# A change to a kernel

A Trainium2 kernel in raw Bass. Each change is traced through the code before it is run; then its result is given, and at the end why.

## The inputs

From the reference program:

~~~python
kernel_name = 'mk_macaron_d2_jaxref_r8_c8ab09'
~~~

The reference program's inputs, by name, type and shape:

~~~text
L0_attn_x: float32 [32, 256, 128]
L0_attn_Wqkv_w: float32 [384, 128]
L0_attn_Wqkv_b: float32 [384]
L0_attn_gn_w: float32 [128]
L0_attn_gn_b: float32 [128]
L0_attn_out_w: float32 [128, 128]
L0_attn_out_b: float32 [128]
L0_ffn_gate_w: float32 [8, 128]
L0_ffn_gate_b: float32 [8]
L0_ffn_w1: float32 [8, 256, 128]
L0_ffn_b1: float32 [8, 256]
L0_ffn_w3: float32 [8, 256, 128]
L0_ffn_b3: float32 [8, 256]
L0_ffn_w2: float32 [8, 128, 128]
L0_ffn_b2: float32 [8, 128]
L0_ffn_sw1: float32 [256, 128]
L0_ffn_sb1: float32 [256]
L0_ffn_sw3: float32 [256, 128]
L0_ffn_sb3: float32 [256]
L0_ffn_sw2: float32 [128, 128]
L0_ffn_sb2: float32 [128]
L1_attn_norm_w: float32 [128]
L1_attn_Wq: float32 [128, 128]
L1_attn_Wk: float32 [128, 128]
L1_attn_Wv: float32 [128, 128]
L1_attn_Wbeta: float32 [8, 128]
L1_attn_bbeta: float32 [8]
L1_attn_Wig: float32 [8, 128]
L1_attn_big: float32 [8]
L1_attn_Wog: float32 [8, 128]
L1_attn_bog: float32 [8]
L1_attn_Wout: float32 [128, 128]
L1_attn_bout: float32 [128]
L1_ffn_Wg: float32 [8, 128]
L1_ffn_ln_scale: float32 [8, 128]
L1_ffn_ln_bias: float32 [8, 128]
L1_ffn_W1: float32 [8, 128, 32]
L1_ffn_b1: float32 [8, 32]
L1_ffn_W2: float32 [8, 32, 128]
L1_ffn_b2: float32 [8, 128]
~~~

## The kernel

This version passes the check below. Parts that the changes do not touch are left out, as marked.

~~~python
from contextlib import ExitStack
import numpy as np
import concourse.bass as bass
from concourse import mybir
F32 = mybir.dt.float32
BF16 = mybir.dt.bfloat16
ALU = mybir.AluOpType
ACT = mybir.ActivationFunctionType
AX = mybir.AxisListType
P = 128
D = 128
T = 4
N = T * P
BATCH_TILES = 2
NB = T // BATCH_TILES
E = 8
NE = E + 1
F = 128
LIMIT, ALPHA = 7.0, 1.702
NH1, DH1 = 8, 16
EPS = 1e-5
RMS_EPS = 1e-6
Z_LEAST = -43.0
class Op:
    def __init__(self, stream, engine, emit, waits):
        self.stream, self.engine, self.emit, self.waits = stream, engine, emit, waits
        self.needed, self.ordinal = False, None
        self.fenced = False
        self.own_semaphore = False
class LastRound:
    def __init__(self, stream, engine):
        self.stream, self.engine = stream, engine
ENGINES = ("sync", "tensor", "vector", "scalar", "gpsimd")
class Stream:
    def __init__(self, name):
        self.name, self.steps = name, [[]]
    def step(self):
        self.steps.append([])
    def put(self, engine, emit, *waits):
        op = Op(self.name, engine, emit, [w for w in waits if w is not None])
        for w in op.waits:
            if isinstance(w, Op):
                w.needed = True
        self.steps[-1].append(op)
        return op
    def pe(self, emit, *waits):
        return self.put("tensor", emit, *waits)
    def dve(self, emit, *waits):
        return self.put("vector", emit, *waits)
    def act(self, emit, *waits):
        return self.put("scalar", emit, *waits)
    def pool(self, emit, *waits):
        return self.put("gpsimd", emit, *waits)
    def sp(self, emit, *waits):
        return self.put("sync", emit, *waits)
    def last(self, *engines):
        return [LastRound(self.name, e) for e in engines]
class Buf:
    def __init__(self, ap, free):
        self.ap, self.free = ap, list(free)
def build(nc, dram, x_in, out):
    chunks = x_in.shape[0] // N
    rounds = chunks // 2
    x_v = x_in.rearrange("(c t p) d -> c p t d", t=T, p=P)
    out_v = out.rearrange("(c t p) d -> c p t d", t=T, p=P)
    with ExitStack() as ctx:
        def sb(name, shape, dt=F32):
            return ctx.enter_context(nc.sbuf_tensor(name, shape, dt))
        const = {}
        staged = ("sel", "sel1", "later")
        for name, ap in dram.items():
            if name not in staged:
                const[name] = sb("w_" + name, list(ap.shape), ap.dtype)
        for name in ("sel", "nsel", "sel1", "later", "ident_b"):
            shape = dram[{"nsel": "sel", "ident_b": "ident"}.get(name, name)].shape
            const[name] = sb("w_" + name, list(shape), BF16)
        w13, w2, b13, b2s = const["w13"], const["w2"], const["b13"], const["b2s"]
        f1_w1s = sb("f1_w1s", [P, E * 32])
        f1_b1s = sb("f1_b1s", [P, 2])
        f1_b2p = sb("f1_b2p", [E, 3, D], BF16)
        f1_b2r = sb("f1_b2r", [E, 2, D])
        a1_wqkv = sb("a1_wqkv", [P, 3 * D])
        a1_wg = sb("a1_wg", [P, 3 * NH1])
        half_neg = sb("half_neg", [P, T])
        fence = ctx.enter_context(nc.semaphore("fence"))
        load_sem = ctx.enter_context(nc.semaphore("weights_loaded"))
        setup_dve = ctx.enter_context(nc.semaphore("setup_vector"))
        setup_pe = ctx.enter_context(nc.semaphore("setup_tensor"))
        n_loads = len(dram)
        streams = []
        for si, sn in enumerate("ab"):
            s = Stream(sn)
            s.index = si
            s.sems = {e: ctx.enter_context(nc.semaphore(f"{e}_{sn}")) for e in ENGINES}
            s.store_sem = ctx.enter_context(nc.semaphore(f"stored_{sn}"))
            s.banks = [ctx.enter_context(nc.psum_tensor(f"bank{k}_{sn}", [P, N], F32)) for k in range(4)]
            def tile(name, shape, dt=F32, sn=sn):
                return sb(f"{name}_{sn}", shape, dt)
            s.x_load = tile("x_load", [P, T, D])
            s.x = tile("x", [P, T, D])
            s.x_bias = tile("x_bias", [P, T, D])
            s.x_store = tile("x_store", [P, T, D])
            s.xn = tile("xn", [P, T, D])
            s.xt = tile("xt", [P, N])
            s.stats = tile("stats", [P, T, 6])
            s.mv = tile("mv", [P, T, 2])
            s.ve = tile("ve", [P, T])
            s.rstd = tile("rstd", [P, T])
            s.small = {k: tile(k, [P, T, E]) for k in
                       ("lg", "ex", "sc", "bi", "ge", "oh1", "b2_", "oh2", "oh", "cw", "r1_", "r2_")}
            s.red = {k: tile(k, [P, T]) for k in ("mx", "sm", "rc", "m1", "i1", "m2", "i2")}
            s.cw9 = tile("cw9", [P, T, NE])
            s.cw3 = tile("cw3", [P, T, 3, E], BF16)
            s.cwt = tile("cwt", [NE, N])
            s.cwt3 = tile("cwt3", [3 * E, N], BF16)
            arena = s.arena = tile("arena", [P, 12, N])
            def piece(i, n=1, t=None, arena=arena):
                ap = arena[:, i:i + n, :].rearrange("p a n -> p (a n)")
                return ap.rearrange("p (t d) -> p t d", t=t) if t else ap
            s.ffn = {k: [piece(i), piece(i + 1)] for k, i in
                     (("tg", 0), ("tl", 2), ("hg", 4), ("hl", 6), ("gs", 8), ("am", 10))}
            s.kv = piece(0, 2, T)
            s.qt = piece(2)
            s.kvm = tile("kvm", [P, NB, D])
            s.ctxn = piece(3)
            s.gn = {k: tile("gn_" + k, [P, NB]) for k in ("mean", "dev", "vv", "ve", "r", "sc", "t", "bi")}
            s.gst = tile("gst", [P, NB, 6])
            s.gmv = tile("gmv", [P, NB, 2])
            s.mask = tile("mask", [P, T, E], BF16)
            s.maskt = tile("maskt", [E, N], BF16)
            s.z = tile("z", [P, T, 3 * NH1])
            s.zc = tile("zc", [P, T, 3 * NH1])
            s.ez = tile("ez", [P, T, 3 * NH1])
            s.e1 = tile("e1", [P, T, 3 * NH1])
            s.lnf = tile("lnf", [P, T, NH1])
            s.gio = tile("gio", [P, T, 2 * NH1])
            s.lc = tile("lc", [P, T, NH1])
            s.lrest = tile("lrest", [P, T, NH1])
            s.ec = tile("ec", [P, T, NH1])
            s.es = tile("es", [P, T, NH1])
            s.lc3 = tile("lc3", [P, T, 3, NH1], BF16)
            s.lct3 = tile("lct3", [3 * NH1, N], BF16)
            s.qk = piece(0, 2, T)
            s.v = piece(6, 1, T)
            s.rc = piece(2, 2, T)
            s.rs = piece(4, 2, T)
            s.qpar = [tile(f"qpar{i}", [P, T, D]) for i in range(2)]
            s.kg = piece(7, 1, T)
            s.kgs = tile("kgs", [P, NB, D])
            s.qd = tile("qd", [P, NB, D])
            s.kt = piece(0)
            s.qpt = [piece(1), piece(4)]
            s.qdt = tile("qdt", [P, NB, P])
            s.st = tile("st", [P, NB, D])
            s.dec = [piece(8), piece(9)]
            s.att = [piece(10), piece(11)]
            s.yo = piece(2, 1, T)
            s.yot = piece(5)
            record(nc, s, const, dict(f1_w1s=f1_w1s, f1_b1s=f1_b1s, f1_b2p=f1_b2p, a1_wqkv=a1_wqkv,
                                      a1_wg=a1_wg, half_neg=half_neg), x_v, out_v)
            streams.append(s)
        lag = 4
        order = []
        a, b = streams[0].steps, streams[1].steps
        for i in range(len(a) + lag):
            order += a[i] if i < len(a) else []
            order += b[i - lag] if 0 <= i - lag < len(b) else []
        queues = {e: [op for op in order if op.engine == e] for e in ENGINES}
        totals = {}
        for s in streams:
            for e in ENGINES:
                mine = [op for op in queues[e] if op.stream == s.name]
                counted = [op for op in mine if not op.own_semaphore]
                if counted:
                    counted[-1].needed = True
                n = 0
                for op in mine:
                    if op.needed:
                        n += 1
                        op.ordinal = n
                totals[s.name, e] = n
        sems = {(s.name, e): s.sems[e] for s in streams for e in ENGINES}
        def run(engine_name, eng):
            step = 16 if engine_name == "sync" else 1
            for s in streams:
                eng.sem_inc(s.sems[engine_name], 1)
                if engine_name == "scalar":
                    eng.sem_inc(s.store_sem, 1)
            with eng.Fori(0, rounds) as r:
                seen = {}
                for op in queues[engine_name]:
                    for w in op.waits:
                        key = (w.stream, w.engine)
                        k = w.ordinal if isinstance(w, Op) else 0
                        if seen.get(key, -1) >= k:
                            continue
                        seen[key] = k
                        unit = 16 if w.engine == "sync" else 1
                        eng.wait_ge(sems[key], r * (totals[key] * unit) + (k * unit + 1))
                        if op.fenced:
                            eng.sem_inc(fence, 1)
                    ins = op.emit(eng, r)
                    if op.needed:
                        ins.then_inc(sems[op.stream, op.engine], step)
        arena = streams[0].arena
        stage = {
            "sel": arena[0:3 * E, 0:2, :].rearrange("p a (e n) -> p (a e) n", n=P),
            "sel1": arena[0:E, 2, 0:2 * P].rearrange("p (j n) -> p j n", j=2),
            "later": arena[:, 3, 0:P],
        }
        block = ctx.enter_context(nc.Block())
        @block.sync
        def _(eng):
            for name, ap in dram.items():
                eng.dma_start(stage[name] if name in stage else const[name][:], ap).then_inc(load_sem, 16)
            run("sync", eng)
        @block.tensor
        def _(eng):
            eng.wait_ge(load_sem, 16 * n_loads)
            for j in range(2):
                for e in range(4):
                    col = (4 * j + e) * 32
                    ins = eng.matmul(streams[0].banks[0][32 * e:32 * e + 32, j:j + 1],
                                     const["f1_w1"][:, col:col + 32],
                                     const["f1_lnb"][:, 4 * j + e:4 * j + e + 1], start=True, stop=True)
            ins.then_inc(setup_pe, 1)
            eng.wait_ge(setup_dve, 10)
            run("tensor", eng)
        @block.vector
        def _(eng):
            eng.memset(half_neg[:], -0.5).then_inc(setup_dve, 1)
            n = 1
            for s in streams:
                eng.memset(s.cw9[:, :, E:NE], 1.0)
                eng.memset(s.qpar[0][:], 0.0)
                eng.memset(s.qpar[1][:], 0.0)
            eng.wait_ge(load_sem, 16 * n_loads)
            eng.tensor_tensor(f1_w1s[:].rearrange("p (e h) -> p e h", e=E),
                              const["f1_w1"][:].rearrange("p (e h) -> p e h", e=E),
                              const["f1_lns"][:].unsqueeze(2).broadcast_to([P, E, 32]),
                              ALU.mult).then_inc(setup_dve, 1)
            eng.tensor_scalar(a1_wqkv[:], const["a1_wqkv"][:], const["a1_nw"][:], None,
                              ALU.mult).then_inc(setup_dve, 1)
            eng.tensor_scalar(a1_wg[:], const["a1_wg"][:], const["a1_nw"][:], None,
                              ALU.mult).then_inc(setup_dve, 1)
            for name in ("sel", "sel1", "later"):
                eng.tensor_copy(const[name][:], stage[name])
            eng.tensor_copy(const["ident_b"][:], const["ident"][:])
            eng.tensor_scalar(const["nsel"][:], stage["sel"], -1.0, None, ALU.mult)
            n = 4
            eng.tensor_copy(f1_b2p[:, 0, :], const["f1_b2"][:]).then_inc(setup_dve, 1)
            for k in range(2):
                n += 1
                eng.wait_ge(setup_dve, n)
                src = const["f1_b2"][:] if k == 0 else f1_b2r[:, 0, :]
                eng.tensor_tensor(f1_b2r[:, k, :], src, f1_b2p[:, k, :], ALU.subtract).then_inc(setup_dve, 1)
                n += 1
                eng.wait_ge(setup_dve, n)
                eng.tensor_copy(f1_b2p[:, k + 1, :], f1_b2r[:, k, :]).then_inc(setup_dve, 1)
            n += 1
            assert n == 9
            eng.wait_ge(setup_pe, 1)
            eng.tensor_tensor(f1_b1s[:], streams[0].banks[0][:, 0:2], const["f1_b1"][:],
                              ALU.add).then_inc(setup_dve, 1)
            eng.wait_ge(setup_dve, 10)
            run("vector", eng)
        @block.scalar
        def _(eng):
            eng.wait_ge(load_sem, 16 * n_loads)
            eng.wait_ge(setup_dve, 10)
            run("scalar", eng)
            for s in streams:
                eng.wait_ge(s.store_sem, 16 * rounds + 1)
        @block.gpsimd
        def _(eng):
            eng.wait_ge(load_sem, 16 * n_loads)
            eng.wait_ge(setup_dve, 10)
            run("gpsimd", eng)
def record(nc, s, c, w, x_v, out_v):
    ident, ident_b = c["ident"], c["ident_b"]
    prev = s.last("tensor", "vector", "scalar")
    bank = [Buf(b, prev) for b in s.banks]
    H0, H1, Y, M = bank
    def bc(ap, shape):
        return ap.broadcast_to(shape)
    loaded = s.sp(lambda e, r: e.dma_start(s.x_load[:], x_v[r * 2 + s.index]), *s.last("vector", "gpsimd"))
    loaded.fenced = True
    s.step()
    def flat(t):
        return t[:].rearrange("p t d -> p (t d)")
    def norm(x, x_ready, a, b, xt_free):
        for t in range(T):
            op = s.dve(lambda e, r, t=t: e.bn_stats(s.stats[:, t, :], x[:, t, :]), x_ready, *s.last("vector"))
        st = op
        for t in range(T):
            op = s.dve(lambda e, r, t=t: e.bn_aggr(s.mv[:, t, :], s.stats[:, t, :]), st)
            op.fenced = True
        ve = s.dve(lambda e, r: e.tensor_scalar(s.ve[:], s.mv[:, :, 1], a, b, ALU.mult, ALU.add), op)
        rs = s.pool(lambda e, r: e.tensor_tensor(s.rstd[:], s.ve[:], w["half_neg"][:], ALU.pow), ve)
        s.step()
        done = []
        for t in range(T):
            xn = s.dve(lambda e, r, t=t: e.tensor_scalar(s.xn[:, t, :], x[:, t, :], s.mv[:, t, 0:1],
                                                         s.rstd[:, t:t + 1], ALU.subtract, ALU.mult),
                       rs, *s.xn_free)
            done.append(xn)
        for t in range(T):
            tr = s.pe(lambda e, r, t=t: e.transpose(M.ap[:, t * P:(t + 1) * P], s.xn[:, t, :], ident[:]),
                      done[t], *M.free)
        s.xn_free = [tr]
        cp = s.act(lambda e, r: e.copy(s.xt[:], M.ap[:]), tr, *xt_free)
        M.free = [cp]
        s.step()
        return cp, tr
    s.xn_free = s.last("tensor")
    s.xt_free = s.last("tensor")
    def logits(weight, xt_ready):
        for t in range(T):
            op = s.pe(lambda e, r, t=t: e.matmul(M.ap[:, t * E:(t + 1) * E], s.xt[:, t * P:(t + 1) * P],
                                                 weight[:], start=True, stop=True), xt_ready, *M.free)
        return op
    def first_best(src, src_ready, mx, rank, best, onehot):
        w8 = c["w8"][:].unsqueeze(1).broadcast_to([P, T, E])
        k = s.small
        o = s.dve(lambda e, r: e.tensor_reduce(s.red[mx][:], src, AX.X, ALU.max), src_ready)
        o = s.dve(lambda e, r: e.tensor_tensor(k["ge"][:], src, bc(s.red[mx][:].unsqueeze(2), [P, T, E]),
                                               ALU.is_ge), o)
        o = s.dve(lambda e, r: e.tensor_tensor(k["ge"][:], k["ge"][:], w8, ALU.mult), o)
        o = s.dve(lambda e, r: e.tensor_reduce(s.red[rank][:], k["ge"][:], AX.X, ALU.max), o)
        o = s.dve(lambda e, r: e.tensor_tensor(onehot, w8, bc(s.red[rank][:].unsqueeze(2), [P, T, E]),
                                               ALU.is_equal), o)
        return o
    def bf16_parts(src, src_ready, parts, free):
        k = s.small
        o = s.dve(lambda e, r: e.tensor_copy(parts[:, :, 0, :], src), src_ready, *free)
        o = s.dve(lambda e, r: e.tensor_tensor(k["r1_"][:], src, parts[:, :, 0, :], ALU.subtract), o)
        o = s.dve(lambda e, r: e.tensor_copy(parts[:, :, 1, :], k["r1_"][:]), o)
        o = s.dve(lambda e, r: e.tensor_tensor(k["r2_"][:], k["r1_"][:], parts[:, :, 1, :], ALU.subtract), o)
        return s.dve(lambda e, r: e.tensor_copy(parts[:, :, 2, :], k["r2_"][:]), o)
    def ffn0(x, x_ready, x_out, x_out_free):
        xt_ready, _ = norm(x, x_ready, 1.0, EPS, s.xt_free)
        k, red = s.small, s.red
        lg = logits(c["gate"], xt_ready)
        mv = M.ap[:, 0:T * E].rearrange("p (t e) -> p t e", e=E)
        o = s.dve(lambda e, r: e.tensor_reduce(red["mx"][:], mv, AX.X, ALU.max), lg)
        o = s.dve(lambda e, r: e.tensor_tensor(k["lg"][:], mv, bc(red["mx"][:].unsqueeze(2), [P, T, E]),
                                               ALU.subtract), o)
        M.free = [o]
        o = s.act(lambda e, r: e.activation(k["ex"][:], k["lg"][:], ACT.Exp), o)
        s.step()
        o = s.dve(lambda e, r: e.tensor_reduce(red["sm"][:], k["ex"][:], AX.X, ALU.add), o)
        o = s.dve(lambda e, r: e.reciprocal(red["rc"][:], red["sm"][:]), o)
        sc = s.dve(lambda e, r: e.tensor_tensor(k["sc"][:], k["ex"][:],
                                                bc(red["rc"][:].unsqueeze(2), [P, T, E]), ALU.mult), o)
        o = s.dve(lambda e, r: e.tensor_tensor(k["bi"][:], k["sc"][:],
                                               c["gate_b"][:].unsqueeze(1).broadcast_to([P, T, E]),
                                               ALU.add), sc)
        o = first_best(k["bi"][:], o, "m1", "i1", None, k["oh1"][:])
        o = s.dve(lambda e, r: e.scalar_tensor_tensor(k["b2_"][:], k["oh1"][:], -3.0e38, k["bi"][:],
                                                      ALU.mult, ALU.add), o)
        o = first_best(k["b2_"][:], o, "m2", "i2", None, k["oh2"][:])
        o = s.dve(lambda e, r: e.tensor_tensor(k["oh"][:], k["oh1"][:], k["oh2"][:], ALU.add), o)
        cw = s.dve(lambda e, r: e.tensor_tensor(s.cw9[:, :, 0:E], k["sc"][:], k["oh"][:], ALU.mult), o,
                   *s.cw_free)
        parts = bf16_parts(s.cw9[:, :, 0:E], cw, s.cw3, s.cw_free)
        s.step()
        for t in range(T):
            o = s.pe(lambda e, r, t=t: e.transpose(M.ap[0:NE, t * P:(t + 1) * P], s.cw9[:, t, :], ident[:]),
                     cw, *M.free)
        cwt = s.act(lambda e, r: e.copy(s.cwt[:], M.ap[0:NE, :]), o, *s.cwt_free)
        M.free = [cwt]
        mb = M.ap[:].bitcast(BF16)
        for t in range(T):
            o = s.pe(lambda e, r, t=t: e.transpose(mb[0:3 * E, t * P:(t + 1) * P],
                                                   s.cw3[:, t, :, :].rearrange("p k e -> p (k e)"),
                                                   ident_b[:]), parts, *M.free)
        s.cw_free = [o]
        cwt3 = s.act(lambda e, r: e.copy(s.cwt3[:], mb[0:3 * E, 0:N]), o, *s.cwt_free)
        M.free = [cwt3]
        s.step()
        yfirst = [True]
        def half(e_, part, t_buf, h_buf, tfree, hfree):
            m3 = s.pe(lambda e, r: e.matmul(H0.ap[:], w13_(e_, 2 * part), s.xt[:], start=True, stop=True),
                      xt_ready, *H0.free)
            m1 = s.pe(lambda e, r: e.matmul(H1.ap[:], w13_(e_, 2 * part + 1), s.xt[:], start=True, stop=True),
                      *H1.free)
            t = s.act(lambda e, r: e.activation(t_buf[:], H0.ap[:], ACT.Identity,
                                                bias=c["b13"][:, e_, 2 * part:2 * part + 1]), m3, *tfree)
            H0.free = [t]
            h = s.dve(lambda e, r: e.scalar_tensor_tensor(h_buf[:], H1.ap[:],
                                                          c["b13"][:, e_, 2 * part + 1:2 * part + 2],
                                                          t_buf[:], ALU.add, ALU.mult), m1, t, *hfree)
            H1.free = [h]
            return m1, h
        def w13_(e_, part):
            return c["w13"][:, e_, part, :]
        def down(e_, a_buf, ready):
            for t in range(T):
                first = yfirst[0]
                yfirst[0] = False
                o = s.pe(lambda e, r, t=t, first=first: e.matmul(
                    Y.ap[:, t * D:(t + 1) * D], a_buf[:, t * P:(t + 1) * P], c["w2"][:, e_, :],
                    start=first, stop=False, skip_group_check=True), ready, *Y.free)
            return o
        pending = None
        for e_ in range(NE):
# ... lines 407 to 409 left out
            s.use["tg", i] = [h]
            g = s.dve(lambda e, r, hg=hg: e.tensor_scalar(hg[:], hg[:], LIMIT, None, ALU.min), h)
            ga = s.act(lambda e, r, hg=hg, gs=gs: e.activation(gs[:], hg[:], ACT.Gelu_apprx_sigmoid), g,
                       *s.use["gs", i])
            s.use["hg", i] = [ga]
            s.step()
            if pending:
                o = down(*pending)
                s.use["am", 1 - i] = [o]
                s.step()
            m, h = half(e_, 1, tl, hl, s.use["tl", i], s.use["hl", i])
            s.use["tl", i] = [h]
            l = s.dve(lambda e, r, hl=hl: e.tensor_scalar(hl[:], hl[:], LIMIT, -LIMIT, ALU.min, ALU.max), h)
            if e_ < E:
                cb = s.pe(lambda e, r, e_=e_: e.matmul(M.ap[:], c["sel"][:, e_, :], s.cwt3[:], start=True,
# ... lines 425 to 432 left out
            pending = (e_, am, a)
            s.step()
        s.xt_free = [m]
        o = down(*pending)
# ... lines 437 to 444 left out
        Y.free = [res]
        s.step()
        return res
    s.use = {(n, i): s.last("vector", "scalar", "tensor") for n in ("tg", "tl", "hg", "hl", "gs", "am")
             for i in range(2)}
    s.cw_free = s.last("tensor")
    s.cwt_free = s.last("tensor")
    def attn0(x, x_ready):
        xt_ready, tr = norm(x, x_ready, 1.0, EPS, s.xt_free)
# ... lines 454 to 457 left out
        qs = s.act(lambda e, r: e.activation(s.qt[:], M.ap[:], ACT.Identity, bias=c["a0_bq"][:]), q,
                   *s.last("tensor"))
        M.free = [qs]
        kvs = []
        for b, B in enumerate((H0, H1)):
            for j in range(BATCH_TILES):
                t = b * BATCH_TILES + j
# ... lines 465 to 468 left out
            kv = s.dve(lambda e, r, b=b, B=B, bias=bias: e.tensor_tensor(
                s.kv[:, b * BATCH_TILES:(b + 1) * BATCH_TILES, :],
                B.ap[:].rearrange("p (j n) -> p j n", j=BATCH_TILES), bias, ALU.add), o, *s.last("tensor"))
            B.free = [kv]
            kvs.append(kv)
        s.xt_free = [o]
        s.step()
        for b in range(NB):
            for j in range(BATCH_TILES):
# ... lines 478 to 489 left out
        ctx_ready = o
        s.step()
        g = s.gn
        for b in range(NB):
            o = s.dve(lambda e, r, b=b: e.bn_stats(s.gst[:, b, :], M.ap[:, b * 256:(b + 1) * 256]), ctx_ready)
        st = o
        for b in range(NB):
            o = s.dve(lambda e, r, b=b: e.bn_aggr(s.gmv[:, b, :], s.gst[:, b, :]), st)
            o.fenced = True
        gm = s.pe(lambda e, r: e.matmul(Y.ap[:, 0:NB], c["avg4"][:], s.gmv[:, :, 0], start=True, stop=True),
# ... lines 500 to 509 left out
        o = s.pool(lambda e, r: e.tensor_tensor(g["r"][:], g["ve"][:], w["half_neg"][:, 0:NB], ALU.pow), o)
        s.step()
        sc = s.dve(lambda e, r: e.tensor_scalar(g["sc"][:], g["r"][:], c["a0_gnw"][:], None, ALU.mult), o)
        o = s.dve(lambda e, r: e.tensor_tensor(g["t"][:], g["mean"][:], g["sc"][:], ALU.mult), sc)
        o = s.dve(lambda e, r: e.tensor_scalar(g["bi"][:], g["t"][:], -1.0, c["a0_gnb"][:], ALU.mult,
                                               ALU.add), o)
        for b in range(NB):
            cn = s.act(lambda e, r, b=b: e.activation(s.ctxn[:, b * 256:(b + 1) * 256],
                                                      M.ap[:, b * 256:(b + 1) * 256], ACT.Identity,
                                                      bias=g["bi"][:, b:b + 1], scale=g["sc"][:, b:b + 1]),
                       o, *s.last("tensor"))
        M.free = [cn]
        for t in range(T):
# ... lines 523 to 525 left out
        H0.free = [res]
        s.step()
        return res
    def ffn1(x, x_ready, x_out, x_out_free):
        xt_ready, _ = norm(x, x_ready, 1.0 + EPS, EPS * EPS, s.xt_free)
# ... lines 531 to 537 left out
        hs = []
        for j, B in enumerate((H0, H1)):
            m = s.pe(lambda e, r, j=j, B=B: e.matmul(B.ap[:], w["f1_w1s"][:, j * P:(j + 1) * P], s.xt[:],
                                                     start=True, stop=True), xt_ready, *B.free)
# ... lines 542 to 544 left out
            B.free = [ga]
            hs.append(ga)
        s.xt_free = [m]
        s.step()
        for t in range(T):
            o = s.pe(lambda e, r, t=t: e.transpose(mb[0:E, t * P:(t + 1) * P], s.mask[:, t, :], ident_b[:]),
                     mk, *M.free)
        mt = s.act(lambda e, r: e.copy(s.maskt[:], mb[0:E, 0:N]), o, *s.maskt_free)
        M.free = [mt]
        s.step()
        gm = []
        for j in range(2):
# ... lines 557 to 561 left out
            s.use["gs", j] = [o]
            gm.append(o)
        s.step()
        first = True
        for t in range(T):
# ... lines 567 to 571 left out
            for j in range(3):
                o = s.pe(lambda e, r, t=t, j=j: e.matmul(
                    Y.ap[:, t * D:(t + 1) * D], s.maskt[:, t * P:(t + 1) * P], w["f1_b2p"][:, j, :],
                    start=False, stop=(t == T - 1 and j == 2), skip_group_check=True), mt)
        s.use["am", 0] = [o]
        s.use["am", 1] = [o]
# ... lines 578 to 580 left out
        Y.free = [res]
        s.step()
        return res
    s.maskt_free = s.last("tensor")
    def attn1(x, x_ready):
        xt_ready, tr = norm(x, x_ready, 1.0 + RMS_EPS, EPS * RMS_EPS, s.xt_free)
        G = 3 * NH1
        ring = [H0, H1, M]
        turn = [0]
        def take():
            turn[0] += 1
            return ring[turn[0] % 3]
        xb = s.pool(lambda e, r: e.tensor_tensor(s.x_bias[:], x[:], c["a1_ob"][:].unsqueeze(1)
                                                 .broadcast_to([P, T, D]), ALU.add), x_ready, tr)
        B = take()
# ... lines 596 to 601 left out
        B.free = [z]
        o = s.dve(lambda e, r: e.tensor_scalar(s.zc[:], s.z[:], Z_LEAST, None, ALU.max), z)
        o = s.act(lambda e, r: e.activation(s.ez[:], s.zc[:], ACT.Exp, scale=-1.0), o)
        e1 = s.dve(lambda e, r: e.tensor_scalar(s.e1[:], s.ez[:], 1.0, None, ALU.add), o)
        lnf = s.act(lambda e, r: e.activation(s.lnf[:], s.e1[:, :, 0:NH1], ACT.Ln), e1)
        gio = s.dve(lambda e, r: e.reciprocal(s.gio[:], s.e1[:, :, NH1:G]), e1)
        s.step()
        for t in range(T):
            B = take()
            o = s.pe(lambda e, r, t=t, B=B: e.matmul(B.ap[:, 0:3 * D], s.xt[:, t * P:(t + 1) * P],
                                                     w["a1_wqkv"][:], start=True, stop=True), xt_ready, *B.free)
            qk = s.act(lambda e, r, t=t, B=B: e.copy(s.qk[:, t, :], B.ap[:, 0:2 * D]), o, *s.last("vector"))
            v = s.act(lambda e, r, t=t, B=B: e.copy(s.v[:, t, :], B.ap[:, 2 * D:3 * D]), *s.last("tensor"))
            B.free = [v]
        s.xt_free = [o]
        s.step()
        NHH = 2 * NH1
        hd = DH1 // 2
        def heads(tl):
            return tl[:].rearrange("p t (h d) -> p t h d", h=NHH)
# ... lines 622 to 631 left out
        for par in range(2):
            def view(tl, par=par):
                return tl[:, :, 0:D].rearrange("p t (g h d) -> p t g h d", h=2, d=DH1)[:, :, :, par, :]
            qps.append(s.dve(lambda e, r, par=par, view=view: e.tensor_tensor(
                view(s.qpar[par]), view(s.rc), view(s.rs), ALU.add), o2, *s.last("tensor")))
        s.step()
        B = take()
        NL = T * NH1
# ... lines 640 to 650 left out
        es = s.act(lambda e, r: e.activation(s.es[:], s.lrest[:], ACT.Exp, scale=-1.0), lr)
        parts = bf16_parts(s.lc[:], lc, s.lc3, s.last("tensor"))
        def hv(ap):
            return ap.rearrange("p t (h d) -> p t h d", h=NH1)
        kg = s.dve(lambda e, r: e.tensor_tensor(hv(s.kg[:]), hv(s.rc[:, :, D:2 * D]),
                                                s.gio[:, :, 0:NH1].unsqueeze(3)
                                                .broadcast_to([P, T, NH1, DH1]), ALU.mult),
                   ks, gio, *s.last("tensor"))
        kgs = s.dve(lambda e, r: e.tensor_tensor(
            hv(s.kgs[:]), hv(s.kg[:, 0:T:2, :]), s.es[:, 0:T:2, :].unsqueeze(3)
            .broadcast_to([P, NB, NH1, DH1]), ALU.mult), kg, es, *s.last("tensor"))
        for par in range(2):
            def view(tl, par=par):
                return tl.rearrange("p t (g h d) -> p t g h d", h=2, d=DH1)[:, :, :, par, :]
            ecv = s.ec[:, 1:T:2, :].rearrange("p t (g h) -> p t g h", h=2)[:, :, :, par]
            qd = s.dve(lambda e, r, par=par, view=view, ecv=ecv: e.tensor_tensor(
                view(s.qd[:]), view(s.qpar[par][:, 1:T:2, :]),
                ecv.unsqueeze(3).broadcast_to([P, NB, NH1 // 2, DH1]), ALU.mult), qps[1], ec,
                *s.last("tensor"))
        s.step()
        tgt = [(s.kg, s.kt, kg, T), (s.qpar[0], s.qpt[0], qps[0], T), (s.qpar[1], s.qpt[1], qps[1], T)]
        got = []
        for src, dst, ready, n in tgt:
            B = take()
            for t in range(n):
                o = s.pe(lambda e, r, t=t, src=src, B=B: e.transpose(B.ap[:, t * P:(t + 1) * P], src[:, t, :],
                                                                     ident[:]), ready, *B.free)
            cp = s.act(lambda e, r, dst=dst, B=B: e.copy(dst[:], B.ap[:]), o, *s.last("tensor"))
            B.free = [cp]
            got.append(cp)
        B = take()
        for j in range(NB):
            o = s.pe(lambda e, r, j=j, B=B: e.transpose(B.ap[:, j * P:(j + 1) * P], s.qd[:, j, :], ident[:]),
                     qd, *B.free)
        qdt = s.act(lambda e, r, B=B: e.copy(s.qdt[:].rearrange("p b n -> p (b n)"), B.ap[:, 0:NB * P]), o,
                    *s.last("tensor"))
        B.free = [qdt]
        B = take()
        bb = B.ap[:].bitcast(BF16)
        for t in range(T):
            o = s.pe(lambda e, r, t=t, bb=bb: e.transpose(bb[0:3 * NH1, t * P:(t + 1) * P],
                                                          s.lc3[:, t, :, :].rearrange("p k e -> p (k e)"),
                                                          ident_b[:]), parts, *B.free)
        lct = s.act(lambda e, r, bb=bb: e.copy(s.lct3[:], bb[0:3 * NH1, 0:N]), o, *s.last("tensor"))
        B.free = [lct]
        s.step()
        B = take()
        for b in range(NB):
# ... lines 699 to 701 left out
        st = s.dve(lambda e, r, B=B: e.tensor_tensor(s.st[:], B.ap[:, 0:NB * D]
                                                     .rearrange("p (b d) -> p b d", b=NB),
                                                     c["blk16"][:].unsqueeze(1).broadcast_to([P, NB, D]),
                                                     ALU.mult), o, *s.last("tensor"))
        B.free = [st]
        for b in range(NB):
            t = b * BATCH_TILES + 1
            o = s.pe(lambda e, r, b=b, t=t: e.matmul(Y.ap[:, t * D:(t + 1) * D], s.qdt[:, b, :], s.st[:, b, :],
                                                     start=(b == 0), stop=False, skip_group_check=True),
                     st, qdt, *Y.free)
        s.step()
        dec_free = [s.last("tensor", "vector"), s.last("tensor", "vector")]
        att_free = [s.last("tensor"), s.last("tensor")]
        def pv(h, ready):
            for t in range(T):
                o = s.pe(lambda e, r, t=t, h=h: e.matmul(
                    Y.ap[:, t * D + h * DH1:t * D + (h + 1) * DH1], s.att[h % 2][:, t * P:(t + 1) * P],
                    s.v[:, t, h * DH1:(h + 1) * DH1], start=False,
                    stop=(h == NH1 - 1 and t == T - 1), skip_group_check=True), ready)
            att_free[h % 2] = [o]
            return o
        pend = None
        for h in range(NH1):
            strip, par = 32 * (h // 2), h % 2
            B = take()
# ... lines 727 to 738 left out
            B = take()
# ... lines 740 to 750 left out
            pend = (h, at)
            s.step()
        o = pv(*pend)
        yo = s.dve(lambda e, r: e.tensor_tensor(hv(s.yo[:]), Y.ap[:].rearrange("p (t h d) -> p t h d", t=T, h=NH1),
                                               s.gio[:, :, NH1:2 * NH1].unsqueeze(3)
                                               .broadcast_to([P, T, NH1, DH1]), ALU.mult), o,
                  *s.last("tensor"))
        Y.free = [yo]
        B = take()
# ... lines 760 to 762 left out
        yt = s.act(lambda e, r, B=B: e.activation(s.yot[:], B.ap[:], ACT.Copy, scale=float(DH1) ** -0.5), o,
                   *s.last("tensor"))
        B.free = [yt]
        s.step()
        B = take()
        for t in range(T):
# ... lines 769 to 771 left out
        B.free = [res]
        s.step()
        return res
    r_ = ffn0(s.x_load, loaded, s.x, s.last("vector", "gpsimd"))
# ... lines 776 to 778 left out
    r_ = attn1(s.x, r_)
    s.dve(lambda e, r: e.wait_ge(s.store_sem, r * 16 + 1)).own_semaphore = True
    r_ = ffn1(s.x, r_, s.x_store, [])
    s.act(lambda e, r: e.dma_start(out_v[r * 2 + s.index], s.x_store[:]).then_inc(s.store_sem, 16),
          r_).own_semaphore = True
def constants():
    k = {}
    k["ident"] = np.eye(P, dtype=np.float32)
    k["w8"] = np.tile(np.arange(E, 0, -1, dtype=np.float32), (P, 1))
    sel = np.zeros((3 * E, E, P), np.float32)
# ... lines 789 to 802 left out
    half = DH1 // 2
    inv = (np.float32(1.0) / np.float32(10000.0) ** (np.arange(half, dtype=np.float32) / np.float32(half)))
    pos = (np.arange(T) % BATCH_TILES)[None] * P + i[:, None]
    ang = pos[:, :, None].astype(np.float32) * inv.astype(np.float32)
# ... lines 807 to 810 left out
def kernel(**inputs):
    import concourse.bacc as _bacc
    from concourse.bass_utils import run_bass_kernel_spmd as _run
    a = {k: np.asarray(v) for k, v in inputs.items()}
    f0, f1, a0, a1 = "L0_ffn_", "L1_ffn_", "L0_attn_", "L1_attn_"
    x = a[a0 + "x"]
    def rows(v):
        return np.tile(v[None], (P, 1))
    def w13(w, sw):
        v = np.concatenate([w, sw[None]], 0).reshape(NE, F, 2, D)
        return v.transpose(3, 0, 2, 1)
    def b13(b, sb_):
        return np.concatenate([b, sb_[None]], 0).reshape(NE, F, 2).transpose(1, 0, 2)
# ... lines 824 to 858 left out
    dram = {k: nc.dram_tensor("in_" + k, v.shape, mybir.dt.from_np(v.dtype), kind="ExternalInput").ap()
            for k, v in lay.items()}
    arrays["x_dram"] = np.ascontiguousarray(x.reshape(-1, D))
    x_in = nc.dram_tensor("x_dram", arrays["x_dram"].shape, F32, kind="ExternalInput").ap()
    out = nc.dram_tensor("out_dram", arrays["x_dram"].shape, F32, kind="ExternalOutput").ap()
    build(nc, dram, x_in, out)
    r = _run(nc, [arrays], core_ids=[0])
    return r.results[0]["out_dram"].reshape(x.shape)
~~~

## The check

Each version is built for the chip and then run in the instruction-level simulator with its race detector on. The run must end, and the outputs must be finite and agree with the reference within bounds. A version can fail by a data race, a semaphore race, a deadlock, NaN or inf, wrong values, a read of memory that it has not written, or a refusal by the build. The simulator fills memory that was never written with NaN and refuses most reads of bytes that still belong to an earlier tile.

## Change 1, to the kernel above

~~~diff
--- before.py
+++ after.py
@@ -13,6 +13,7 @@
 N = T * P
 BATCH_TILES = 2
 NB = T // BATCH_TILES
+OFFSET = 0.5
 E = 8
 NE = E + 1
 F = 128
@@ -25,6 +26,7 @@
     def __init__(self, stream, engine, emit, waits):
         self.stream, self.engine, self.emit, self.waits = stream, engine, emit, waits
         self.needed, self.ordinal = False, None
+        self.behind = 0
         self.fenced = False
         self.own_semaphore = False
 class LastRound:
@@ -55,6 +57,42 @@
         return self.put("sync", emit, *waits)
     def last(self, *engines):
         return [LastRound(self.name, e) for e in engines]
+class Estimate:
+    @staticmethod
+    def columns(ap):
+        n = 1
+        for k in ap.shape[1:]:
+            n *= k
+        return n
+    def matmul(self, out, lhsT, rhs, **_):
+        passes = 4 if rhs.dtype == F32 else 1
+        return passes * max(self.columns(out), P) / 2400
+    def transpose(self, out, in_, identity):
+        return P / 2400
+    def one_input(self, out, *_, **__):
+        return 0.07 + self.columns(out) / 960
+    tensor_scalar = tensor_copy = reciprocal = one_input
+    tensor_tensor = scalar_tensor_tensor = one_input
+    def tensor_reduce(self, out, in_, *_):
+        return 0.07 + self.columns(in_) / 960
+    def bn_stats(self, out, in_):
+        return 0.07 + self.columns(in_) / 960
+    def bn_aggr(self, out, in_):
+        return 0.08
+    def activation(self, out, *_, **__):
+        return 0.2 + self.columns(out) / 1200
+    copy = activation
+    def dma_start(self, *_):
+        return 2.0
+def estimated_starts(ops):
+    engine_free = dict.fromkeys(ENGINES, 0.0)
+    start, end = {}, {}
+    for op in ops:
+        t = max([engine_free[op.engine]] + [end[w] + 0.1 for w in op.waits if isinstance(w, Op)])
+        took = 0.0 if op.own_semaphore else op.emit(Estimate(), 0)
+        start[op], end[op] = t, t + took
+        engine_free[op.engine] = end[op]
+    return start, max(end.values())
 class Buf:
     def __init__(self, ap, free):
         self.ap, self.free = ap, list(free)
@@ -159,17 +197,38 @@
             record(nc, s, const, dict(f1_w1s=f1_w1s, f1_b1s=f1_b1s, f1_b2p=f1_b2p, a1_wqkv=a1_wqkv,
                                       a1_wg=a1_wg, half_neg=half_neg), x_v, out_v)
             streams.append(s)
-        lag = 4
+        keyed = []
+        for s, offset in zip(streams, (0.0, OFFSET)):
+            ops = [op for step in s.steps for op in step]
+            starts, length = estimated_starts(ops)
+            for i, op in enumerate(ops):
+                t = starts[op] + offset * length
+                if t >= length:
+                    op.behind = 1
+                    t -= length
+                keyed.append((t, s.index, i, op))
+        for s in streams:
+            mine = sorted((k for k in keyed if k[1] == s.index), key=lambda k: k[2])
+            cut = next((k[2] for k in mine if k[3].behind), None)
+            for k in mine:
+                k[3].behind = int(cut is not None and k[2] >= cut)
         order = []
-        a, b = streams[0].steps, streams[1].steps
-        for i in range(len(a) + lag):
-            order += a[i] if i < len(a) else []
-            order += b[i - lag] if 0 <= i - lag < len(b) else []
+        lanes = []
+        for s in streams:
+            mine = sorted((k for k in keyed if k[1] == s.index), key=lambda k: (-k[3].behind, k[2]))
+            t, lane = 0.0, []
+            for k in mine:
+                t = max(t, k[0]) if k[3].engine == "tensor" else t
+                lane.append((t, k[3]))
+            lanes.append(lane)
+        while any(lanes):
+            lane = min((l for l in lanes if l), key=lambda l: l[0][0])
+            order.append(lane.pop(0)[1])
         queues = {e: [op for op in order if op.engine == e] for e in ENGINES}
         totals = {}
         for s in streams:
             for e in ENGINES:
-                mine = [op for op in queues[e] if op.stream == s.name]
+                mine = [op for step in s.steps for op in step if op.engine == e]
                 counted = [op for op in mine if not op.own_semaphore]
                 if counted:
                     counted[-1].needed = True
@@ -186,22 +245,29 @@
                 eng.sem_inc(s.sems[engine_name], 1)
                 if engine_name == "scalar":
                     eng.sem_inc(s.store_sem, 1)
-            with eng.Fori(0, rounds) as r:
+            def once(r, chosen):
                 seen = {}
                 for op in queues[engine_name]:
+                    if op.behind not in chosen:
+                        continue
+                    mine = r - op.behind if op.behind else r
                     for w in op.waits:
                         key = (w.stream, w.engine)
                         k = w.ordinal if isinstance(w, Op) else 0
-                        if seen.get(key, -1) >= k:
+                        if seen.get(key, (-9, 0)) >= (-op.behind, k):
                             continue
-                        seen[key] = k
+                        seen[key] = (-op.behind, k)
                         unit = 16 if w.engine == "sync" else 1
-                        eng.wait_ge(sems[key], r * (totals[key] * unit) + (k * unit + 1))
+                        eng.wait_ge(sems[key], mine * (totals[key] * unit) + (k * unit + 1))
                         if op.fenced:
                             eng.sem_inc(fence, 1)
-                    ins = op.emit(eng, r)
+                    ins = op.emit(eng, mine)
                     if op.needed:
                         ins.then_inc(sems[op.stream, op.engine], step)
+            once(0, (0,))
+            with eng.Fori(1, rounds) as r:
+                once(r, (0, 1))
+            once(rounds, (1,))
         arena = streams[0].arena
         stage = {
             "sel": arena[0:3 * E, 0:2, :].rearrange("p a (e n) -> p (a e) n", n=P),
~~~

### Trace

1. Hunks in order.
   - `OFFSET = 0.5`: a Python number.
   - `self.behind = 0`: a new field on each `Op`.
   - `Estimate`, `estimated_starts`: call every `emit`, except those of ops with `own_semaphore = True`, on a stand-in engine at build time. No buffer or semaphore is touched.
   - The ordering block: `lag` goes. `behind` is assigned per op, and the two streams are merged by estimated time, so all five queues change.
   - `totals`: `mine` is now taken in record order from `s.steps`. This affects ordinals on `s.sems`.
   - `run`: one `Fori(0, rounds)` becomes `once(0, (0,))`, `Fori(1, rounds)` with both classes, and `once(rounds, (1,))`. Wait thresholds and `x_v`/`out_v` indices now use `mine`, and `seen` holds pairs.

2. Does the stand-in accept every visible `emit`? `op.emit(Estimate(), 0)` meets `bn_stats`, `bn_aggr`, `tensor_scalar`, `tensor_tensor`, `tensor_copy`, `tensor_reduce`, `reciprocal`, `scalar_tensor_tensor`, `copy`, `activation`, `matmul`, `transpose` and `dma_start`. All are defined.
   - `start=`, `stop=` and `skip_group_check=` fall into `**_`; `bias=` and `scale=` fall into `**__`.
   - The two ops whose result is not a plain number are the store with its `.then_inc` and the vector `wait_ge`. Both carry `own_semaphore = True`, and `took = 0.0 if op.own_semaphore` skips their emission.
   - Some emits in ffn0, ffn1, attn0 and attn1 are left out, so their methods are not seen here.
   - `end[w]` exists for each `Op` wait, because a wait always names an op recorded earlier in the same stream.

3. Which ops get `behind = 1` in stream a, whose offset is 0? The final store starts at `end[res] + 0.1` and takes 0, so its start equals its end. That end is also the largest in the stream, if no unseen op ends later. Then `t >= length` holds with equality, and the store of stream a is marked behind. This looks accidental. In iteration r the store then runs first in lane a, with `mine = r - 1`:
   - It waits for `r_` of round r-1 and writes `out_v[(r-1)*2 + 0]`.
   - The vector op `wait_ge(s.store_sem, r * 16 + 1)` of round r needs stores 0 to r-1 finished. These give 1 + 16r, and the last was issued at the head of the same iteration on the scalar queue.
   - At r = 0 the wait asks for 1, which the initial `sem_inc(s.store_sem, 1)` supplies.
   - The last store comes from `once(rounds, (1,))` with mine = rounds-1, so `16 * rounds + 1` is reached.

   The odd marking costs nothing in correctness.

4. Stream b: `cut` is the first record index that passes the length, and every op from it on becomes behind. So the class is a clean suffix of the record, even though starts are not monotone across engines. The sort key `(-behind, index)` puts suffix(r-1) before prefix(r). By trip:
   - `once(0)` runs prefix(0).
   - r = 1 runs suffix(0), prefix(1).
   - Middle r runs suffix(r-1), prefix(r).
   - r = rounds-1 runs suffix(rounds-2), prefix(rounds-1).
   - The tail runs suffix(rounds-1).

   Joined together, this is the record order, round after round, with none skipped or doubled.

5. Can the merge reorder one stream? `lane.pop(0)` takes only the head, and the choice is only between lanes. A tensor op after the cut with an unsubtracted `t` near `length` could push all later entries of lane b late. That would spoil the interleave, though not the order within b. Overlap is lost at worst.

6. Do ordinals match completion counts? `totals` uses record order, and the queue has the same order per stream and engine. If the vector total of b is V, op k of round m completes count m*V + k + 1, including the initial 1. The wait is `mine * (totals[key] * unit) + (k * unit + 1)` with mine = m. A suffix op in iteration r waiting on a prefix op k of round r-1 asks (r-1)*V + k + 1, the right value. For sync, total 1 and unit 16 give 16m + 17 for the load of round m, again right.

7. Could the new `seen` drop a needed wait? Suffix pairs are (-1, k) and prefix pairs are (0, k).
   - After (-1, V), a `LastRound` wait in the prefix is (0, 0). Since (-1, V) >= (0, 0) is false, the wait for r*V + 1 is emitted.
   - In the suffix, (-1, 7) covers (-1, 3), a lower threshold of the same round.
   - The default (-9, 0) covers nothing.

   Each `once` starts with an empty dict, so extra waits appear but none vanish. The old code skipped by the same monotone rule, and a suffix op whose old wait was skipped thanks to a prefix wait now either emits it or has an equal or stronger one. This closes on the tuple comparison itself.

8. Deadlock? All engines filter one global `order`. A behind op of round r-1 waits on prefix ops of the previous trip, earlier suffix ops of this trip, or round r-2. A prefix op of round r waits on earlier prefix ops or on round r-1, whose suffix stands earlier in the same stream's order. No wait points forward, so the queues cannot form a cycle. On sync, load b(r) waits for suffix b(r-1), and load a(r+1) queues behind it; nothing in suffix b(r-1) needs load a(r+1).

9. Data hazards between streams: tiles and four banks each are per stream (`_{sn}`, `bank{k}_{sn}`), and constants are only read in `run`. The staging area in `streams[0].arena` and the setup use of `banks[0]` end before `setup_dve` reaches 10. Tensor, vector, scalar and gpsimd wait for that before `run`. The sync engine starts early, but its `run` ops write only `x_load`.
   - Is `x_load` of b overwritten while round r-1 still reads it? The load waits for `last("vector", "gpsimd")`, both at r*total + 1, so all counted vector and gpsimd work of round r-1 is done.
   - The Trainium skill says two DMAs in flight on one semaphore can fill each other's count. Here load r follows a vector wait on round r-1, which itself waited for load r-1. Store r of a stream follows the vector wait on store r-1. So one transfer per semaphore is in flight.

10. Fences: `sem_inc(fence, 1)` still follows each emitted wait of a fenced op. `fence` is waited on nowhere in the printed code.

11. Builder side: in the loop `mine = r - 1` is an expression. The peeled calls use plain integers, so `x_v[0 * 2 + s.index]` and `wait_ge(sem, int)` are static. `(r - 1) * 2 + 1` stays in range for r from 1 to rounds-1. With rounds = 1 the loop would be `Fori(1, 1)`, whose treatment is not shown. The Trainium skill does not say. No SBUF or PSUM size changes.

12. Weighing: the per-stream sequence and thresholds are preserved, and only the interleave changes. The riskiest new access is the `x_load` write of stream b in the trip that also finishes its previous round. It is closed by `*s.last("vector", "gpsimd")` with pair (0, 0) not covered by (-1, k). The remaining doubt is an unseen emit without a stand-in method, or a builder limit on `r - 1` or on a short loop. The forecast is a pass.

Verdict before the run: it passes the check (chance of passing: 84 in 100).

### Result

The version passed the check.

## Why change 1 passed

A near version deadlocked:

~~~text
DeadlockException: Deadlock detected!
simulate(): machine quiescent with 33 timeline(s) still parked — deadlock:
  core 0 I-113: parked on SemWait { wait: SyncWait { sync_type: semaphore, id: 106, ant_name: Some("vector_a"), wait_mode: sem_ge_reg, wait_value: None, wait_reg: Some("SP_tmp_110") }, receive_overhead_ns: 0 }
  core 0 I-3312: parked on SemWait { wait: SyncWait { sync_type: semaphore, id: 112, ant_name: Some("vector_b"), wait_mode: sem_ge_imm, wait_value: Some(110), wait_reg: None }, receive_overhead_ns: 11 }
[cut]
~~~

From that version to this one:

~~~diff
--- before.py
+++ after.py
@@ -229,5 +229,5 @@
         for s in streams:
             for e in ENGINES:
-                mine = [op for op in queues[e] if op.stream == s.name]
+                mine = [op for step in s.steps for op in step if op.engine == e]
                 counted = [op for op in mine if not op.own_semaphore]
                 if counted:
~~~

The change makes each queue list a stream's work rotated: the key `(-k[3].behind, k[2])` puts the suffix of round r-1 before the prefix of round r. Execution is not rotated from the start. `once(0, (0,))` runs prefix(0) first, then each trip runs a suffix and a prefix, so completions still follow record order. A wait of `mine * (totals[key] * unit) + (k * unit + 1)` is therefore right only if ordinals count in record order. The line `mine = [op for step in s.steps for op in step if op.engine == e]` does this. This rule comes from the code.

The near version numbered from `queues[e]`. Suffix ops got the low ordinals and prefix ops got theirs raised by the number of suffix ops with `needed` set on the same engine. In the prologue nothing from the suffix has run, so a prefix wait asks for increments that never come. The message fits: I-3312 is parked on `vector_b` with an immediate value of 110, likely a wait in `once(0, (0,))`, whose thresholds are plain integers. I-113, waiting on `vector_a` through an SP register, is likely the next load in the loop, held up because the shared engines stand behind stream b's wait. The message names neither pair. In the first kernel the queue order was record order, so the same old line was harmless.

On a chip. No chip run of this version is shown, and a pass in the simulator leaves that open.

The trace in hindsight. The forecast was right. Steps 4 and 6 decided it: prefix and suffix join in record order, and completion counts are m*V + k + 1. Step 6 is false in "the queue has the same order per stream and engine": the queue holds the suffix before the prefix, as step 4 itself says. What matches record order is the executed sequence, so its formula stands. Step 1 overstates with "all five queues change": the sync queue, with its one load per stream, still lists load a and then load b. Step 12 names the `x_load` write as riskiest, while the near version broke on the ordinals. The pass settles the doubts about unseen emits in `Estimate` and about `r - 1`. A run with one round stays not run. Step 2 rested partly on left-out emits and said so.

To carry over. When a loop is software-pipelined with a peeled prologue, check that semaphore ordinals are counted in the order in which one round's increments really arrive, not in the rotated order of the loop body.
